# A change to a kernel

A Trainium2 kernel in raw Bass. Each change is traced through the code before it is run; then its result is given, and at the end why.

## The inputs

The reference program's inputs, by name, type and shape:

~~~text
x: float32 [4, 512, 128]
ctx_1024: float32 [4, 32, 128]
L0_attn_Wq: float32 [128, 128]
L0_attn_Wk: float32 [128, 128]
L0_attn_Wv: float32 [128, 128]
L0_attn_Wo: float32 [128, 128]
L0_attn_bo: float32 [128]
L0_xattn_Wq: float32 [128, 1024]
L0_xattn_bq: float32 [1024]
L0_xattn_Wk: float32 [128, 1024]
L0_xattn_bk: float32 [1024]
L0_xattn_Wv: float32 [128, 1024]
L0_xattn_bv: float32 [1024]
L0_xattn_Wo: float32 [1024, 128]
L0_xattn_bo: float32 [128]
L0_ffn_router_w: float32 [128, 8]
L0_ffn_gate_proj: float32 [8, 128, 352]
L0_ffn_up_proj: float32 [8, 128, 352]
L0_ffn_down_proj: float32 [8, 352, 128]
~~~

## The kernel

This version passes the check below. Parts that the changes do not touch are left out, as marked.

~~~python
from contextlib import ExitStack
import concourse.bass as bass
from concourse import mybir
F32 = mybir.dt.float32
BF16 = mybir.dt.bfloat16
F16 = mybir.dt.float16
I32 = mybir.dt.int32
ALU = mybir.AluOpType
ACT = mybir.ActivationFunctionType
AX = mybir.AxisListType
P = 128
B, T, D = 4, 512, 128
NTOK = B * T
NT = NTOK // P
TPB = T // P
H1, DH = 16, 8
H2, DX, M = 16, 64, 32
HM = H2 * M
BM = B * M
NPAIR = H2 // 2
KT4 = HM // P
E, F = 8, 352
NF = -(-F // P)
FP = NF * P
TOPK = 2
NPK = TOPK * NT
NSLOT = TOPK * NTOK // P + E - 1
UNR = 3
NIT = NSLOT // UNR
EPS_Z = 1e-6
EPS_LN = 1e-5
BIG = 1e30
assert NIT * UNR == NSLOT
C_ID = 0
C_TRI = C_ID + P
C_BLK = C_TRI + P
C_SEG = C_BLK + P
C_REV = C_SEG + P
C_IOTA = C_REV + P
C_ONES = C_IOTA + P
C_J128 = C_ONES + P
C_TOK = C_J128 + NSLOT
C_DUMMY = C_TOK + NPK
C_HALF = C_DUMMY + NSLOT
C_EPS = C_HALF + 16
C_NEG = C_EPS + 1
NCONST = C_NEG + 1
VWT_BANK = (1, 2, 4, 5)
VW_BANK = (6, 7, 1, 2)
B_ID, B_STRICT, B_ONE, B_MASK = 0, P, 2 * P, 3 * P
NCONSTB = B_MASK + HM
SEMS = """ld_x0 ld_x1 ld_wqkv ld_wo1 ld_router ld_const ld_tables ld_constb ld_ctx ld_wk ld_wv ld_wq ld_bias ld_wo2 ld_gu ld_dn ld_bo1
 kt_ps vt_ps kt_sb vt_sb g_ps g_sb c_ps c_hi c_r1 c_mid c_r2 c_split csT_ps csT_sb crow_zero crow_ld
 vwt_ps vwt_sb vw_ps vw_sb xb_ready
 qkv_ps er_ready v_ready feat kc_ready kq_ready den_ready z_ready kv_ready u0_ps u1_ps qu_ready intra_ready
 s_ps sblk_ready qt_ps qt_sb inter_ps comb_ready out_ready outT_ps oT_sb wo_ps y1_ready st1_ready var1_ready
 ve1_ready rs1_ready nb1_ready x1_ready x1t_ps x1t_sb sc_ps max_ready sd_ready exp_ready sum_ready rsm_ready pn_ready
 pt_ps pt_sb pv_ps y2_ready st2_ready var2_ready ve2_ready rs2_ready nb2_ready x2_ready x2_ld x2t_ps x2t_sb rt_ps
 logits_ready route e2_ready onehot_ready rank_ps rowsel_ready slot_ps src_ready texp_ready dst_ready gathered xgt_ps xgt_sb
 wb_ready gate_ps up_ps silu_ready a_ready down_ps y_ready z_first z_sum z_st dl_ready z_var z_ve z_rs z_nb zn_ready zn_last out_st""".split()
def decoder_layer(nc, xn, xT, wqkv, wo1, bo1, consts, constb, ctxT, wk, wv, wqT, biases, wo2, router,
                  wgu, wdn, out):
    x2_dram = nc.dram_tensor("x2_rows", (NTOK, D), F32, kind="Internal").ap()
    y_dram = nc.dram_tensor("expert_rows", (TOPK * NTOK + NSLOT * P, D), F32, kind="Internal").ap()
    with ExitStack() as ctx:
        def sb(name, shape, dt=F32):
            return ctx.enter_context(nc.sbuf_tensor(name, shape, dt))
        S = {n: ctx.enter_context(nc.semaphore(n)) for n in SEMS}
        xt_loaded = [ctx.enter_context(nc.semaphore(f"xt_loaded{c}")) for c in range(TPB)]
        x2_stored = [ctx.enter_context(nc.semaphore(f"x2_stored{c}")) for c in range(TPB)]
        y_ld = [ctx.enter_context(nc.semaphore(f"y_ld{g}")) for g in range(4)]
        xg_loaded = [ctx.enter_context(nc.semaphore(f"xg_loaded{c}")) for c in range(UNR)]
        y_scattered = [ctx.enter_context(nc.semaphore(f"y_scattered{c}")) for c in range(UNR)]
        c32 = sb("c32", [P, NCONST])
        cb = sb("cb", [P, NCONSTB], BF16)
        wqkv_sb = sb("wqkv_sb", [P, 3 * D])
        wo1_sb = sb("wo1_sb", [P, D])
        bo1_sb = sb("bo1_sb", [P, D])
        router_sb = sb("router_sb", [P, E])
        wgu_sb = sb("wgu_sb", [P, E * 2 * FP])
        wdn_sb = sb("wdn_sb", [P, E * NF * D])
        ident, tri = c32[:, C_ID:C_ID + P], c32[:, C_TRI:C_TRI + P]
        blockmask, segment = c32[:, C_BLK:C_BLK + P], c32[:, C_SEG:C_SEG + P]
        identb, strictb, onesb = cb[:, B_ID:B_ID + P], cb[:, B_STRICT:B_STRICT + P], cb[:, B_ONE:B_ONE + P]
        causalb = cb[:, B_MASK:B_MASK + HM]
        ctx_sb = sb("ctx_sb", [P, BM])
        early = sb("early", [P, 8 * H2 * DX])
        part = lambda k, n=1: early[:, k * H2 * DX:(k + n) * H2 * DX]
        wk_sb, wv_sb = part(0), part(1)
        wq_sb = part(2).rearrange("p (q d) -> p q d", q=NPAIR)
        wo2_sb = part(3).rearrange("p (q d) -> p q d", q=NPAIR)
        kT = part(4).rearrange("p (q m) -> p q m", q=NPAIR)
        vT = part(5).rearrange("p (q m) -> p q m", q=NPAIR)
        vwT = part(6, 2).rearrange("p (b m) -> p b m", b=B)
        yk = part(0, 4).rearrange("p (k n d) -> p k n d", k=TOPK, d=D)
        z = part(4, 2).rearrange("p (n d) -> p n d", d=D)
        zn = part(6, 2).rearrange("p (n d) -> p n d", d=D)
        bias_sb = sb("bias_sb", [P, 2 * NPAIR + H2 + 1])
        G = sb("G", [P, B, HM])
        VW = sb("VW", [P, B, KT4 * D])
        c_r = sb("c_r", [P, 2, H2])
        c_parts = sb("c_parts", [P, 3, H2], BF16)
        c_partsT = sb("c_partsT", [H2, 3, BM], BF16)
        crow = sb("crow", [P, H2, BM], BF16)
        x_all = sb("x_all", [P, NT, D])
        xb_all = sb("xb_all", [P, NT, D])
        xT_sb = sb("xT_sb", [P, TPB, P])
        ex = sb("ex", [P, 2, 2 * D])
        rl = sb("rl", [P, 2, 2 * D])
        vn = sb("vn", [P, 2, D])
        qk = sb("qk", [P, 2, 2 * D])
        kcum = sb("kcum", [P, D])
        kcq = sb("kcq", [P, D + H1])
        den = sb("den", [P, H1])
        Z = sb("Z", [P, H1])
        kv = sb("kv", [P, 2, DH * D])
        qu = sb("qu", [P, DH * D])
        intra = sb("intra", [P, D])
        osum = sb("osum", [P, D])
        on_t = sb("on_t", [P, D])
        sblk = sb("sblk", [P, D])
        qT = sb("qT", [P, P])
        oT = sb("oT", [P, P])
        y1 = sb("y1", [P, 2, D])
        st = sb("st", [P, 2, 6])
        mv1 = sb("mv1", [P, 2, 2])
        ve = sb("ve", [P, 4])
        negm = sb("negm", [P, 4])
# ... lines 129 to 143 left out
        x2_all = sb("x2_all", [P, NT, D])
# ... lines 145 to 155 left out
        wtop = sb("wtop", [P, TOPK, NT])
# ... lines 157 to 167 left out
        endcmp = sb("endcmp", [P, NSLOT, E])
        texp = sb("texp", [P, NSLOT])
        texpi = sb("texpi", [P, NSLOT], I32)
        rowsel = sb("rowsel", [P, NPK, P], F16)
        tilesel = sb("tilesel", [P, NPK, NSLOT], F16)
        sv = sb("sv", [P, 4, NSLOT])
        src_row = sb("src_row", [P, NSLOT], I32)
        dst_row = sb("dst_row", [P, NSLOT], I32)
        xg = sb("xg", [P, UNR, D])
        xgT = sb("xgT", [P, UNR, P])
        wb = part(4, 4)[:, 0:UNR * 2 * FP].rearrange("p (u f) -> p u f", u=UNR)
        sg = sb("sg", [P, UNR, FP])
        aT = sb("aT", [P, UNR, FP])
        yx = sb("yx", [P, UNR, D])
        stz = sb("stz", [P, NT, 6])
        mvz = sb("mvz", [P, NT, 2])
        vez = sb("vez", [P, NT])
        rsz = sb("rsz", [P, NT])
        negz = sb("negz", [P, NT])
        nbz = sb("nbz", [P, NT])
        ps = [ctx.enter_context(nc.psum_tensor(f"bank{i}", [P, 512], F32)) for i in range(8)]
        block = ctx.enter_context(nc.Block())
        def tile_steps(eng, step, lag):
            for c in range(TPB):
                step(0, c)
            with eng.Fori(1, B) as b:
                for c in range(TPB):
                    step(b, c)
            for c in range(lag):
                step(B, c)
        def on(b, c, lag):
            return not isinstance(b, int) or 0 <= TPB * b + c - lag < NT
        def cnt_of(b, c, lag):
            return TPB * b + (c - lag + 1)
        def carries(b, c, lag):
            k = c - lag
            return 3 * (b + k // TPB) + k % TPB
        def wait(eng, sem, v):
            if not isinstance(v, int) or v > 0:
                eng.wait_ge(sem, v)
        @block.sync
        def _(sp):
            x_rows = xn.rearrange("(n p) d -> p n d", p=P)
            sp.dma_start(xT_sb[:, 0, :], xT[:, 0:P]).then_inc(xt_loaded[0], 16)
            sp.dma_start(wqkv_sb[:], wqkv).then_inc(S["ld_wqkv"], 16)
            sp.dma_start(ctx_sb[:], ctxT).then_inc(S["ld_ctx"], 16)
            sp.dma_start(wk_sb, wk).then_inc(S["ld_wk"], 16)
            sp.dma_start(c32[:, 0:C_REV], consts[:, 0:C_REV]).then_inc(S["ld_const"], 16)
            sp.dma_start(bias_sb[:], biases).then_inc(S["ld_bias"], 16)
            sp.dma_start(wv_sb, wv).then_inc(S["ld_wv"], 16)
            sp.dma_start(wq_sb, wqT).then_inc(S["ld_wq"], 16)
            sp.dma_start(cb[:], constb).then_inc(S["ld_constb"], 16)
            sp.dma_start(wo2_sb, wo2).then_inc(S["ld_wo2"], 16)
            sp.dma_start(xT_sb[:, 1, :], xT[:, P:2 * P]).then_inc(xt_loaded[1], 16)
            sp.dma_start(wo1_sb[:], wo1).then_inc(S["ld_wo1"], 16)
            sp.dma_start(bo1_sb[:], bo1.partition_broadcast(P)).then_inc(S["ld_bo1"], 16)
            sp.dma_start(x_all[:, 0:TPB, :], x_rows[:, 0:TPB, :]).then_inc(S["ld_x0"], 16)
            sp.dma_start(c32[:, C_REV:NCONST], consts[:, C_REV:NCONST]).then_inc(S["ld_tables"], 16)
            for c in range(2, TPB):
                sp.dma_start(xT_sb[:, c, :], xT[:, c * P:(c + 1) * P]).then_inc(xt_loaded[c], 16)
            sp.dma_start(router_sb[:], router).then_inc(S["ld_router"], 16)
            sp.dma_start(x_all[:, TPB:, :], x_rows[:, TPB:, :]).then_inc(S["ld_x1"], 16)
            sp.wait_ge(S["csT_sb"], 1)
            sp.wait_ge(S["crow_zero"], 1)
            for k in range(3):
                sp.dma_start(crow[k:k + 1], c_partsT[:, k, :]).then_inc(S["crow_ld"], 16)
            sp.dma_start(wgu_sb[:], wgu).then_inc(S["ld_gu"], 16)
            sp.dma_start(wdn_sb[:], wdn).then_inc(S["ld_dn"], 16)
            def step(b, c):
                if not isinstance(b, int) or b < B - 1:
                    sp.wait_ge(S["qkv_ps"], cnt_of(b, c, 0))
                    sp.dma_start(xT_sb[:, c, :], xT[:, bass.ds((b + 1) * T + c * P, P)]).then_inc(xt_loaded[c], 16)
                if on(b, c, 4):
                    sp.wait_ge(S["x2_ready"], cnt_of(b, c, 4))
                    sp.dma_start(x2_dram[bass.ds((b - 1) * T + c * P, P), :],
                                 x2_ring[:, c, :]).then_inc(x2_stored[c], 16)
            for c in range(TPB):
                step(0, c)
            with sp.Fori(1, B - 1) as b:
                for c in range(TPB):
                    step(b, c)
            for b in (B - 1, B):
                for c in range(TPB):
                    step(b, c)
            for c in range(TPB):
                sp.wait_ge(x2_stored[c], 16 * (B + 1))
            sp.dma_start(x2_all[:], x2_dram.rearrange("(n p) d -> p n d", p=P)).then_inc(S["x2_ld"], 16)
            for k in range(UNR):
                sp.wait_ge(y_scattered[k], 16 * NIT)
            yv = y_dram[0:TOPK * NTOK, :].rearrange("(k n p) d -> p k n d", p=P, k=TOPK)
            for g in range(4):
                for k in range(TOPK):
                    sp.dma_start(yk[:, k, 4 * g:4 * g + 4, :], yv[:, k, 4 * g:4 * g + 4, :]).then_inc(y_ld[g], 16)
            ov = out.rearrange("(n p) d -> p n d", p=P)
            for g in range(4):
                sp.wait_ge(S["zn_ready"], g + 1)
                if g == 3:
                    sp.wait_ge(S["zn_last"], 1)
                sp.dma_start(ov[:, 4 * g:4 * g + 4, :], zn[:, 4 * g:4 * g + 4, :]).then_inc(S["out_st"], 16)
            sp.wait_ge(S["out_st"], 64)
        @block.tensor
        def _(pe):
            mm = nc.tensor.matmul
            def context_products():
                pe.wait_ge(S["ld_ctx"], 16)
                for w, bank, loaded, done in ((wk_sb, 4, "ld_wk", "kt_ps"), (wv_sb, 6, "ld_wv", "vt_ps")):
                    pe.wait_ge(S[loaded], 16)
                    for q in range(NPAIR):
                        last = mm(ps[bank + q // 4][:, (q % 4) * BM:(q % 4 + 1) * BM], w[:, q * P:(q + 1) * P],
                                  ctx_sb[:], start=True, stop=True)
                    last.then_inc(S[done], 1)
                pe.wait_ge(S["kt_sb"], 1)
                for q in range(NPAIR):
                    last = mm(ps[3][:, 2 * q:2 * q + 2], kT[:, q, :],
                              bias_sb[:, 2 * NPAIR + 2 * q:2 * NPAIR + 2 * q + 2], start=True, stop=True)
                last.then_inc(S["c_ps"], 1)
                def head_products(h, bank, w, t, done):
                    r = slice(DX * (h // NPAIR), DX * (h // NPAIR) + DX)
                    last = mm(ps[bank][:, (h % 4) * BM:(h % 4 + 1) * BM], w[r, h % NPAIR, :], t[r, h % NPAIR, :],
                              start=True, stop=True)
                    if h % 4 == 3:
                        last.then_inc(S[done], 1)
# ... lines 290 to 314 left out
            def step(b, c):
# ... lines 316 to 320 left out
                if on(b, c, 0):
# ... lines 322 to 325 left out
                    pe.wait_ge(xt_loaded[c], 16 * (b + 1))
                    mm(ps[0][:, 0:3 * D], xT_sb[:, c, :], wqkv_sb[:], start=True, stop=True).then_inc(S["qkv_ps"], 1)
                if on(b, c, 2):
                    pe.wait_ge(S["x1_ready"], n(2))
                    wait(pe, S["logits_ready"], n(5))
                    nc.tensor.transpose(ps[4][:, 2 * P:3 * P], x1[:, (c - 2) % TPB, :], ident).then_inc(S["x1t_ps"], 1)
                if on(b, c, 3):
                    pe.wait_ge(S["pn_ready"], n(3))
# ... lines 334 to 351 left out
                if on(b, c, 1):
                    pe.wait_ge(S["out_ready"], n(1))
                    nc.tensor.transpose(ps[7][:, 0:P], on_t[:], ident).then_inc(S["outT_ps"], 1)
                if on(b, c, 3):
                    pe.wait_ge(S["pt_sb"], n(3))
# ... lines 357 to 362 left out
                if on(b, c, 4):
                    pe.wait_ge(S["x2_ready"], n(4))
                    if not on(b, c, 2):
                        wait(pe, S["logits_ready"], n(5))
                    nc.tensor.transpose(ps[4][:, 0:P], x2_ring[:, c, :], ident).then_inc(S["x2t_ps"], 1)
                if on(b, c, 1):
                    pe.wait_ge(S["oT_sb"], n(1))
                    mm(ps[7][:, P:P + D], oT[:], wo1_sb[:], start=True, stop=True).then_inc(S["wo_ps"], 1)
                if on(b, c, 0) and carried:
                    pe.wait_ge(S["feat"], n(0))
                    pe.wait_ge(S["v_ready"], n(0))
                    nc.tensor.transpose(ps[0][:, 0:P], qk[:, c % 2, 0:D], ident).then_inc(S["qt_ps"], 1)
                if on(b, c, 4):
                    pe.wait_ge(S["x2t_sb"], n(4))
                    mm(ps[4][:, P:P + E], x2T[:], router_sb[:], start=True, stop=True).then_inc(S["rt_ps"], 1)
                def running_sum(k):
                    mm(ps[1 + k][:], tri, kv[:, c % 2, k * 512:(k + 1) * 512], start=True,
                       stop=True).then_inc(S[f"u{k}_ps"], 1)
                if first_batch and c == 0:
                    context_products()
# ... lines 383 to 387 left out
                if on(b, c, 0) and carried:
                    pe.wait_ge(S["qt_sb"], carries(b, c, 0))
                    wait(pe, S["y1_ready"], n(1))
                    mm(ps[7][:, 2 * P:2 * P + D], qT[:], sblk[:], start=True, stop=True).then_inc(S["inter_ps"], 1)
                if on(b, c, 0) and c < TPB - 1:
                    if not carried:
                        wait(pe, S["sblk_ready"], carries(b, c, 0))
                    mm(ps[3][:, 0:D], qk[:, c % 2, D:2 * D], vn[:, c % 2, :], start=c == 0, stop=True,
                       skip_group_check=True).then_inc(S["s_ps"], 1)
                if first_batch and c == 3:
                    pe.wait_ge(S["ld_router"], 16)
# ... lines 399 to 401 left out
            mm(ps[0][:, 0:P], strictb, hb, start=True, stop=True)
            mm(ps[0][:, P:2 * P], onesb, hb, start=True, stop=True).then_inc(S["rank_ps"], 1)
            for i in range(NPK):
                if i % 8 == 0:
# ... lines 406 to 411 left out
            def estep(i, u):
                has = lambda lag: not isinstance(i, int) or 0 <= UNR * i + u - lag < NSLOT
                n = lambda lag: UNR * i + (u - lag + 1)
                sl = lambda lag: (u - lag) % UNR
                if has(1):
                    pe.wait_ge(S["wb_ready"], n(1))
                    pe.wait_ge(S["xgt_sb"], n(1))
                    wait(pe, S["silu_ready"], n(2))
                    for k in range(NF):
                        last = mm(ps[0][:, k * P:(k + 1) * P], wb[:, sl(1), k * P:(k + 1) * P], xgT[:, sl(1), :],
                                  start=True, stop=True)
                    last.then_inc(S["gate_ps"], 1)
                if has(0):
                    pe.wait_ge(xg_loaded[u], 16 * (i + 1))
                    wait(pe, S["xgt_sb"], n(1))
                    nc.tensor.transpose(ps[4][:, 0:P], xg[:, u, :], ident).then_inc(S["xgt_ps"], 1)
                if has(1):
                    wait(pe, S["a_ready"], n(2))
                    for k in range(NF):
                        last = mm(ps[1][:, k * P:(k + 1) * P], wb[:, sl(1), FP + k * P:FP + (k + 1) * P],
                                  xgT[:, sl(1), :], start=True, stop=True)
                    last.then_inc(S["up_ps"], 1)
                if has(2):
                    ed = pe.value_load(texpi[0:1, bass.ds(UNR * i + (u - 2), 1)], min_val=0, max_val=E - 1)
                    pe.wait_ge(S["a_ready"], n(2))
                    wait(pe, S["y_ready"], n(3))
                    for k in range(NF):
                        last = mm(ps[3][:, 0:D], aT[:, sl(2), k * P:(k + 1) * P],
                                  wdn_sb[:, bass.ds(ed * (NF * D) + k * D, D)], start=k == 0, stop=k == NF - 1)
                    last.then_inc(S["down_ps"], 1)
            for i in range(2):
                for u in range(UNR):
                    estep(i, u)
            with pe.Fori(2, NIT) as i:
                for u in range(UNR):
                    estep(i, u)
            for u in range(3):
                estep(NIT, u)
        @block.scalar
        def _(ac):
            act_f = nc.scalar.activation
            def context_copies():
                for g in range(4):
                    ac.wait_ge(S["g_ps"], g + 1)
                    act_f(G[:, :, g * P:(g + 1) * P].rearrange("p b (h m) -> p h b m", m=M),
                          ps[4 + g][:].rearrange("p (h b m) -> p h b m", b=B, m=M), ACT.Copy).then_inc(S["g_sb"], 1)
                ac.wait_ge(S["csT_ps"], 1)
                act_f(c_partsT[:].rearrange("p k m -> p (k m)"), ps[3].bitcast(BF16)[0:H2, 0:3 * BM],
                      ACT.Copy).then_inc(S["csT_sb"], 1)
                for b in range(B):
                    ac.wait_ge(S["vw_ps"], b + 1)
                    act_f(VW[:, b, :], ps[VW_BANK[b]][:], ACT.Copy).then_inc(S["vw_sb"], 1)
            def step(b, c):
                n = lambda lag: cnt_of(b, c, lag)
                if on(b, c, 0):
                    s2 = c % 2
                    ac.wait_ge(S["qkv_ps"], n(0))
                    act_f(ex[:, s2, :], ps[0][:, 0:2 * D], ACT.Exp)
                    act_f(rl[:, s2, :], ps[0][:, 0:2 * D], ACT.Relu).then_inc(S["er_ready"], 1)
                if on(b, c, 2):
                    ac.wait_ge(S["x1t_ps"], n(2))
                    act_f(x1T[:], ps[4][:, 2 * P:3 * P], ACT.Copy).then_inc(S["x1t_sb"], 1)
                if on(b, c, 0):
                    act_f(vn[:, c % 2, :], ps[0][:, 2 * D:3 * D], ACT.Copy).then_inc(S["v_ready"], 1)
                if on(b, c, 3):
                    ac.wait_ge(S["pt_ps"], n(3))
                    act_f(pT[:], ps[6][:], ACT.Copy).then_inc(S["pt_sb"], 1)
                if on(b, c, 4):
                    ac.wait_ge(S["nb2_ready"], n(4))
                    ac.wait_ge(x2_stored[c], 16 * b)
                    act_f(x2_ring[:, c, :], y2[:, c % 2, :], ACT.Identity, bias=nb2[:, c % 2:c % 2 + 1],
                          scale=rs2[:, c % 2:c % 2 + 1]).then_inc(S["x2_ready"], 1)
                if on(b, c, 1):
                    ac.wait_ge(S["outT_ps"], n(1))
                    act_f(oT[:], ps[7][:, 0:P], ACT.Copy).then_inc(S["oT_sb"], 1)
                if on(b, c, 4):
                    ac.wait_ge(S["x2t_ps"], n(4))
                    act_f(x2T[:], ps[4][:, 0:P], ACT.Copy).then_inc(S["x2t_sb"], 1)
                if on(b, c, 0) and c > 0:
                    ac.wait_ge(S["qt_ps"], carries(b, c, 0))
                    act_f(qT[:], ps[0][:, 0:P], ACT.Copy).then_inc(S["qt_sb"], 1)
                if on(b, c, 2):
                    ac.wait_ge(S["sd_ready"], n(2))
                    act_f(pr[:, c % 2, :], pr[:, c % 2, :], ACT.Exp, scale=float(DX) ** -0.5).then_inc(S["exp_ready"], 1)
                if on(b, c, 1):
                    s2 = (c - 1) % 2
                    ac.wait_ge(S["nb1_ready"], n(1))
                    act_f(x1[:, (c - 1) % TPB, :], y1[:, s2, :], ACT.Identity, bias=nb1[:, s2:s2 + 1],
                          scale=rs1[:, s2:s2 + 1]).then_inc(S["x1_ready"], 1)
                if isinstance(b, int) and b == 0 and c == 0:
                    context_copies()
            tile_steps(ac, step, 4)
            ac.wait_ge(S["dl_ready"], 1)
            act_f(e2[:], dl[:], ACT.Exp).then_inc(S["e2_ready"], 1)
            ac.preload_act_table_set("silu_and_others")
            ac.wait_ge(S["texp_ready"], 1)
            ac.wait_ge(S["ld_gu"], 16)
            def estep(i, u):
                has = lambda lag: not isinstance(i, int) or 0 <= UNR * i + u - lag < NSLOT
                n = lambda lag: UNR * i + (u - lag + 1)
                if has(0):
                    e = ac.value_load(texpi[0:1, bass.ds(UNR * i + u, 1)], min_val=0, max_val=E - 1)
                    act_f(wb[:, u, :], wgu_sb[:, bass.ds(e * (2 * FP), 2 * FP)], ACT.Copy).then_inc(S["wb_ready"], 1)
                if has(1):
                    ac.wait_ge(S["gate_ps"], n(1))
                    wait(ac, S["a_ready"], n(4))
                    act_f(sg[:, (u - 1) % UNR, :], ps[0][:, 0:FP], ACT.Silu).then_inc(S["silu_ready"], 1)
                if has(0):
                    ac.wait_ge(S["xgt_ps"], n(0))
                    wait(ac, S["up_ps"], UNR * i + u - UNR + 1)
                    act_f(xgT[:, u, :], ps[4][:, 0:P], ACT.Copy).then_inc(S["xgt_sb"], 1)
            for i in range(2):
                for u in range(UNR):
                    estep(i, u)
            with ac.Fori(2, NIT) as i:
                for u in range(UNR):
                    estep(i, u)
            for u in range(3):
                estep(NIT, u)
            for q in range(4):
                ac.wait_ge(S["z_nb"], q + 1)
                for t in range(4 * q, 4 * q + (4 if q < 3 else 2)):
                    last = act_f(zn[:, t, :], z[:, t, :], ACT.Identity, bias=nbz[:, t:t + 1], scale=rsz[:, t:t + 1])
                last.then_inc(S["zn_ready"], 1)
        @block.gpsimd
        def _(pool):
            g = nc.gpsimd
            g.memset(crow[:], 0.0).then_inc(S["crow_zero"], 1)
            def first_residual(k, lo, hi):
                pool.wait_ge(S[f"ld_x{k}"], 16)
                pool.wait_ge(S["ld_bo1"], 16)
                g.tensor_tensor(xb_all[:, lo:hi, :], x_all[:, lo:hi, :], bo1_sb[:].unsqueeze(1).broadcast_to([P, hi - lo, D]),
                                ALU.add).then_inc(S["xb_ready"], 1)
            half = c32[:, C_HALF:C_HALF + 1]
            eps = c32[:, C_EPS:C_EPS + 1]
            neg1 = c32[:, C_NEG:C_NEG + 1]
            def normaliser(k, mv, rs, nb, s2, n):
                pool.wait_ge(S[f"var{k}_ready"], n)
                w = 2 * (k - 1) + s2
                g.tensor_tensor(negm[:, w:w + 1], mv[:, s2, 0:1], neg1, ALU.mult)
                g.tensor_tensor(ve[:, w:w + 1], mv[:, s2, 1:2], eps, ALU.add).then_inc(S[f"ve{k}_ready"], 1)
                pool.wait_ge(S[f"ve{k}_ready"], n)
                g.tensor_tensor(rs[:, s2:s2 + 1], ve[:, w:w + 1], half, ALU.pow).then_inc(S[f"rs{k}_ready"], 1)
                pool.wait_ge(S[f"rs{k}_ready"], n)
                g.tensor_tensor(nb[:, s2:s2 + 1], rs[:, s2:s2 + 1], negm[:, w:w + 1],
                                ALU.mult).then_inc(S[f"nb{k}_ready"], 1)
            def step(b, c):
                n = lambda lag: cnt_of(b, c, lag)
                if on(b, c, 0):
# ... lines 561 to 563 left out
                    g.tensor_tensor(kv[:, s2, :].rearrange("p (d h e) -> p d h e", d=DH, e=DH),
                                    qk[:, s2, D:2 * D].rearrange("p (d h) -> p d h", d=DH).unsqueeze(3)
                                    .broadcast_to([P, DH, H1, DH]),
                                    vn[:, s2, :].rearrange("p (h e) -> p h e", e=DH).unsqueeze(1)
                                    .broadcast_to([P, DH, H1, DH]), ALU.mult).then_inc(S["kv_ready"], 1)
                if isinstance(b, int) and b == 0 and c == 0:
                    first_residual(0, 0, TPB)
# ... lines 571 to 576 left out
                if on(b, c, 2):
                    s2 = (c - 2) % 2
                    pool.wait_ge(S["rsm_ready"], n(2))
                    g.tensor_tensor(pn[:, s2, :].rearrange("p (h m) -> p h m", m=M),
                                    pr[:, s2, :].rearrange("p (h m) -> p h m", m=M),
                                    rsm[:, s2, :].unsqueeze(2).broadcast_to([P, H2, M]), ALU.mult).then_inc(S["pn_ready"], 1)
                if on(b, c, 3):
                    normaliser(2, mv2, rs2, nb2, (c - 3) % 2, n(3))
# ... lines 585 to 588 left out
            for j in range(NSLOT + 6):
                if 0 <= j - 6:
                    t = j - 6
                    if t == 0:
                        pool.wait_ge(S["dst_ready"], 1)
                    pool.wait_ge(S["y_ready"], t + 1)
                    g.indirect_dma_start(y_dram, bass.IndirectOffsetOnAxis(ap=dst_row[:, t:t + 1], axis=0),
                                         yx[:, t % UNR, :], None).then_inc(y_scattered[t % UNR], 16)
                if j < NSLOT:
                    if j >= UNR:
# ... lines 599 to 602 left out
            for q in range(4):
                pool.wait_ge(S["z_var"], q + 1)
                sl = slice(4 * q, 4 * q + 4)
                g.tensor_tensor(vez[:, sl], mvz[:, sl, 1], eps.broadcast_to([P, 4]), ALU.add).then_inc(S["z_ve"], 1)
                pool.wait_ge(S["z_ve"], q + 1)
                g.tensor_tensor(rsz[:, sl], vez[:, sl], c32[:, C_HALF:C_HALF + 4], ALU.pow)
                g.tensor_tensor(negz[:, sl], mvz[:, sl, 0], neg1.broadcast_to([P, 4]), ALU.mult).then_inc(S["z_rs"], 1)
                pool.wait_ge(S["z_rs"], q + 1)
                g.tensor_tensor(nbz[:, sl], rsz[:, sl], negz[:, sl], ALU.mult).then_inc(S["z_nb"], 1)
        @block.vector
        def _(dv):
            v = nc.vector
            TT, TS, STT = v.tensor_tensor, v.tensor_scalar, v.scalar_tensor_tensor
            def context_copies():
# ... lines 617 to 627 left out
                dv.wait_ge(S["c_hi"], 1)
                TT(heads(c_r[:, 0, :]), c_all, heads(c_parts[:, 0, :]), ALU.subtract).then_inc(S["c_r1"], 1)
                dv.wait_ge(S["c_r1"], 1)
                v.tensor_copy(c_parts[:, 1, :], c_r[:, 0, :]).then_inc(S["c_mid"], 1)
                dv.wait_ge(S["c_mid"], 1)
                TT(c_r[:, 1, :], c_r[:, 0, :], c_parts[:, 1, :], ALU.subtract).then_inc(S["c_r2"], 1)
                dv.wait_ge(S["c_r2"], 1)
                v.tensor_copy(c_parts[:, 2, :], c_r[:, 1, :]).then_inc(S["c_split"], 1)
# ... lines 636 to 647 left out
            def step(b, c):
                n = lambda lag: cnt_of(b, c, lag)
                tile = lambda t, lag: t[:, bass.ds(TPB * b + (c - lag), 1), :]
                if on(b, c, 1):
                    dv.wait_ge(S["qu_ready"], n(1))
                    v.tensor_reduce(intra[:], qu[:].rearrange("p (d f) -> p f d", d=DH), AX.X, ALU.add).then_inc(S["intra_ready"], 1)
                if on(b, c, 0):
                    s2 = c % 2
                    dv.wait_ge(S["er_ready"], n(0))
                    STT(qk[:, s2, :], ex[:, s2, :], 1.0, rl[:, s2, :], ALU.min, ALU.add).then_inc(S["feat"], 1)
                if on(b, c, 1) and c > 0:
                    dv.wait_ge(S["s_ps"], carries(b, c, 0))
                    TT(sblk[:], ps[3][:, 0:D], blockmask, ALU.mult).then_inc(S["sblk_ready"], 1)
                if on(b, c, 1) and (c - 1) % TPB:
                    dv.wait_ge(S["intra_ready"], n(1))
# ... lines 663 to 696 left out
                if on(b, c, 1):
                    if isinstance(b, int) and b == 0:
                        dv.wait_ge(S["xb_ready"], min(c, 2))
                    dv.wait_ge(S["wo_ps"], n(1))
                    TT(y1[:, (c - 1) % 2, :].unsqueeze(1), ps[7][:, P:P + D].unsqueeze(1), tile(xb_all, 1),
                       ALU.add).then_inc(S["y1_ready"], 1)
                if on(b, c, 3):
                    dv.wait_ge(S["pv_ps"], n(3))
                    TT(y2[:, (c - 3) % 2, :], ps[6][:, 0:D], x1[:, (c - 3) % TPB, :], ALU.add).then_inc(S["y2_ready"], 1)
                if on(b, c, 1):
                    dv.wait_ge(S["y1_ready"], n(1))
                    v.bn_stats(st[:, 0, :], y1[:, (c - 1) % 2, :]).then_inc(S["st1_ready"], 1)
                if on(b, c, 0):
                    dv.wait_ge(S["den_ready"], n(0))
# ... lines 711 to 713 left out
                if on(b, c, 3):
                    dv.wait_ge(S["y2_ready"], n(3))
                    v.bn_stats(st[:, 1, :], y2[:, (c - 3) % 2, :]).then_inc(S["st2_ready"], 1)
                if on(b, c, 1):
                    v.bn_aggr(mv1[:, (c - 1) % 2, :], st[:, 0, :]).then_inc(S["var1_ready"], 1)
                if on(b, c, 3):
                    dv.wait_ge(S["st2_ready"], n(3))
                if on(b, c, 2):
                    s2 = (c - 2) % 2
                    dv.wait_ge(S["exp_ready"], n(2))
                    v.tensor_reduce(sm[:], pr[:, s2, :].rearrange("p (h m) -> p h m", m=M), AX.X, ALU.add).then_inc(S["sum_ready"], 1)
                if on(b, c, 3):
                    v.bn_aggr(mv2[:, (c - 3) % 2, :], st[:, 1, :]).then_inc(S["var2_ready"], 1)
                if on(b, c, 4):
                    dv.wait_ge(S["rt_ps"], n(4))
                    v.tensor_copy(tile(logits, 4), ps[4][:, P:P + E].unsqueeze(1)).then_inc(S["logits_ready"], 1)
                if on(b, c, 2):
                    dv.wait_ge(S["sum_ready"], n(2))
# ... lines 732 to 734 left out
                def q_times_sum(k):
                    dv.wait_ge(S[f"u{k}_ps"], n(0))
                    return TT(qu[:, 512 * k:512 * k + 512].rearrange("p (a e) -> p a e", e=DH),
                              ps[1 + k][:].rearrange("p (a e) -> p a e", e=DH),
                              qk[:, c % 2, 64 * k:64 * k + 64].unsqueeze(2).broadcast_to([P, 64, DH]), ALU.mult)
# ... lines 740 to 745 left out
            def then(ins):
                count[0] += 1
                ins.then_inc(S["route"], 1)
                dv.wait_ge(S["route"], count[0])
# ... lines 750 to 753 left out
            for k in range(TOPK):
# ... lines 755 to 760 left out
                if k == 0:
                    then(STT(l2nd[:], onehot[:, 0], -3e38, logits[:], ALU.mult, ALU.add))
            TT(hotb[:], onehot[:, 0], onehot[:, 1], ALU.add).then_inc(S["onehot_ready"], 1)
            TT(dl[:], top[:, 1, :], top[:, 0, :], ALU.subtract).then_inc(S["dl_ready"], 1)
            dv.wait_ge(S["rank_ps"], 1)
            totals = ps[0][:, P:2 * P].rearrange("p (n e) -> p e n", e=E)
# ... lines 767 to 790 left out
            for i in range(0, NPK, 8):
                TT(rowsel[:, i:i + 8, :], iota.unsqueeze(1).broadcast_to([P, 8, P]),
                   rowf[:, 0, i:i + 8].unsqueeze(2).broadcast_to([P, 8, P]), ALU.is_equal).then_inc(S["rowsel_ready"], 1)
            dv.wait_ge(S["slot_ps"], 1)
            table = sv[:, 0, :]
            then(v.tensor_copy(table, ps[1][:, 0:NSLOT]))
            then(STT(sv[:, 2, :], table, -1.0, table, ALU.mult, ALU.max))
            TS(src_row[:], sv[:, 2, :], 1.0, -1.0, ALU.max, ALU.add).then_inc(S["src_ready"], 1)
            TS(sv[:, 1, :], sv[:, 2, :], 1.0, -1.0, ALU.max, ALU.add)
            then(TT(endcmp[:], c32[:, C_J128:C_J128 + NSLOT].unsqueeze(2).broadcast_to([P, NSLOT, E]),
                    scan[:, :, NT - 1].unsqueeze(1).broadcast_to([P, NSLOT, E]), ALU.is_ge))
            TS(sv[:, 2, :], table, 0.0, float(NTOK), ALU.is_lt, ALU.mult)
            then(v.tensor_reduce(texp[:], endcmp[:], AX.X, ALU.add))
            TS(texpi[:], texp[:], float(E - 1), None, ALU.min).then_inc(S["texp_ready"], 1)
            STT(sv[:, 3, :], table, 0.0, c32[:, C_DUMMY:C_DUMMY + NSLOT], ALU.is_equal, ALU.mult)
            then(TT(sv[:, 1, :], sv[:, 1, :], sv[:, 2, :], ALU.add))
            TT(dst_row[:], sv[:, 1, :], sv[:, 3, :], ALU.add).then_inc(S["dst_ready"], 1)
            dv.wait_ge(S["e2_ready"], 1)
            then(TS(wtop[:, 1, :], e2[:], 1.0, None, ALU.add))
            then(v.reciprocal(wtop[:, 0, :], wtop[:, 1, :]))
            then(TT(wtop[:, 1, :], wtop[:, 0, :], e2[:], ALU.mult))
            def estep(i, u):
                has = lambda lag: not isinstance(i, int) or 0 <= UNR * i + u - lag < NSLOT
                n = lambda lag: UNR * i + (u - lag + 1)
                sl = (u - 1) % UNR
                if has(3):
                    dv.wait_ge(S["down_ps"], n(3))
                    wait(dv, y_scattered[u], 16 * (i - 1))
                    v.tensor_copy(yx[:, u, :], ps[3][:, 0:D]).then_inc(S["y_ready"], 1)
                if has(1):
                    dv.wait_ge(S["silu_ready"], n(1))
                    dv.wait_ge(S["up_ps"], n(1))
                    wait(dv, S["down_ps"], UNR * i + (u - 1) - UNR + 1)
                    TT(aT[:, sl, :], sg[:, sl, :], ps[1][:, 0:FP], ALU.mult).then_inc(S["a_ready"], 1)
            for i in range(2):
                for u in range(UNR):
                    estep(i, u)
            with dv.Fori(2, NIT) as i:
                for u in range(UNR):
                    estep(i, u)
            for u in range(3):
                estep(NIT, u)
            dv.wait_ge(S["x2_ld"], 16)
            for q in range(4):
                tiles = range(4 * q, 4 * q + 4)
                dv.wait_ge(y_ld[q], 32)
                for t in tiles:
                    last = STT(z[:, t, :], yk[:, 0, t, :], wtop[:, 0, t:t + 1], x2_all[:, t, :], ALU.mult, ALU.add)
                last.then_inc(S["z_first"], 1)
                dv.wait_ge(S["z_first"], q + 1)
                for t in tiles:
                    last = STT(z[:, t, :], yk[:, 1, t, :], wtop[:, 1, t:t + 1], z[:, t, :], ALU.mult, ALU.add)
                last.then_inc(S["z_sum"], 1)
                dv.wait_ge(S["z_sum"], q + 1)
                for t in tiles:
                    last = v.bn_stats(stz[:, t, :], z[:, t, :])
                last.then_inc(S["z_st"], 1)
                dv.wait_ge(S["z_st"], q + 1)
                for t in tiles:
                    last = v.bn_aggr(mvz[:, t, :], stz[:, t, :])
                last.then_inc(S["z_var"], 1)
            dv.wait_ge(S["z_rs"], 4)
            for t in range(NT - 2, NT):
                last = TS(zn[:, t, :], z[:, t, :], mvz[:, t, 0:1], rsz[:, t:t + 1], ALU.subtract, ALU.mult)
            last.then_inc(S["zn_last"], 1)
def layout(inputs):
    import numpy as np
    a = {k: np.asarray(v) for k, v in inputs.items()}
    x = a["x"].reshape(NTOK, D)
    dh = lambda w: w.reshape(D, H1, DH).transpose(0, 2, 1).reshape(D, D)
    wqkv = np.concatenate([dh(a["L0_attn_Wq"]), dh(a["L0_attn_Wk"]), a["L0_attn_Wv"]], axis=1)
    pairs = lambda w: w.reshape(-1, 2, NPAIR, DX).transpose(0, 2, 1, 3).reshape(-1, H2 * DX)
    two = lambda v: pairs(v).reshape(NPAIR, P).T
    bq = np.zeros((2, DX, NPAIR, 2), a["L0_xattn_bq"].dtype)
    for t in range(2):
        bq[t, :, :, t] = two(a["L0_xattn_bq"]).reshape(2, DX, NPAIR)[t]
    biases = np.concatenate([two(a["L0_xattn_bk"]), two(a["L0_xattn_bv"]), bq.reshape(P, H2),
                             a["L0_xattn_bo"].reshape(D, 1)], axis=1)
    dn = a["L0_ffn_down_proj"]
    wdn = np.zeros((E, FP, D), dn.dtype)
    wdn[:, :F] = dn
    wdn = wdn.reshape(E, NF, P, D).transpose(2, 0, 1, 3)
    wgu = np.zeros((D, E, 2, FP), dn.dtype)
    wgu[:, :, 0, :F] = a["L0_ffn_gate_proj"].transpose(1, 0, 2)
    wgu[:, :, 1, :F] = a["L0_ffn_up_proj"].transpose(1, 0, 2)
    i, j = np.arange(P)[:, None], np.arange(P)[None, :]
    c = np.zeros((P, NCONST), np.float32)
    c[:, C_ID:C_ID + P] = i == j
    c[:, C_TRI:C_TRI + P] = i <= j
    c[:, C_BLK:C_BLK + P] = (i % H1) == (j // DH)
    c[:, C_SEG:C_SEG + P] = (j % H1) != 0
    c[:, C_REV:C_REV + P] = E - j % E
    c[:, C_IOTA:C_IOTA + P] = j
    c[:, C_ONES:C_ONES + P] = 1
    c[:, C_J128:C_J128 + NSLOT] = P * np.arange(NSLOT)
    kn = np.arange(NPK)[None, :]
    c[:, C_TOK:C_TOK + NPK] = (P * (kn % NT) + i + 1) * np.where(kn < NT, 1, -1)
    c[:, C_DUMMY:C_DUMMY + NSLOT] = TOPK * NTOK + P * np.arange(NSLOT) + i
    c[:, C_HALF:C_HALF + 16] = -0.5
    c[:, C_EPS] = EPS_LN
    c[:, C_NEG] = -1
    cb = np.zeros((P, NCONSTB), np.float32)
    cb[:, B_ID:B_ID + P] = i == j
    cb[:, B_STRICT:B_STRICT + P] = i < j
    cb[:, B_ONE:B_ONE + P] = 1
    cb[:, B_MASK:B_MASK + HM] = np.where(np.arange(HM)[None, :] % M > i, -BIG, 0)
    return {
        "xn": x, "xT": x.T, "wqkv": wqkv, "wo1": a["L0_attn_Wo"], "bo1": a["L0_attn_bo"].reshape(D),
        "consts": c, "constb": cb.astype(mybir.dt.np(BF16)), "ctxT": a["ctx_1024"].reshape(BM, D).T,
        "wk": pairs(a["L0_xattn_Wk"]), "wv": pairs(a["L0_xattn_Wv"]),
        "wqT": pairs(a["L0_xattn_Wq"]).T.reshape(NPAIR, P, D).transpose(1, 0, 2), "biases": biases,
        "wo2": pairs(a["L0_xattn_Wo"].T).T.reshape(NPAIR, P, D).transpose(1, 0, 2), "router": a["L0_ffn_router_w"],
        "wgu": wgu.reshape(D, E * 2 * FP), "wdn": wdn.reshape(P, E * NF * D),
    }
def kernel(**inputs):
# ... lines 906 to 910 left out
    for name, value in layout(inputs).items():
        value = np.ascontiguousarray(value)
        arrays[f"in_{name}"] = value
        args.append(nc.dram_tensor(f"in_{name}", value.shape, mybir.dt.from_np(value.dtype), kind="ExternalInput").ap())
    out = nc.dram_tensor("out_rows", (NTOK, D), F32, kind="ExternalOutput").ap()
# ... lines 916 to 919 left out
~~~

## The check

Each version is built for the chip and then run in the instruction-level simulator with its race detector on. The run must end, and the outputs must be finite and agree with the reference within bounds. A version can fail by a data race, a semaphore race, a deadlock, NaN or inf, wrong values, a read of memory that it has not written, or a refusal by the build. The simulator fills memory that was never written with NaN and refuses most reads of bytes that still belong to an earlier tile.

## Change 1, to the kernel above

~~~diff
--- before.py
+++ after.py
@@ -45,6 +45,7 @@
 C_EPS = C_HALF + 16
 C_NEG = C_EPS + 1
 NCONST = C_NEG + 1
+Z_BANK = (None, 5, 6, 7)
 VWT_BANK = (1, 2, 4, 5)
 VW_BANK = (6, 7, 1, 2)
 B_ID, B_STRICT, B_ONE, B_MASK = 0, P, 2 * P, 3 * P
@@ -57,7 +58,7 @@
  ve1_ready rs1_ready nb1_ready x1_ready x1t_ps x1t_sb sc_ps max_ready sd_ready exp_ready sum_ready rsm_ready pn_ready
  pt_ps pt_sb pv_ps y2_ready st2_ready var2_ready ve2_ready rs2_ready nb2_ready x2_ready x2_ld x2t_ps x2t_sb rt_ps
  logits_ready route e2_ready onehot_ready rank_ps rowsel_ready slot_ps src_ready texp_ready dst_ready gathered xgt_ps xgt_sb
- wb_ready gate_ps up_ps silu_ready a_ready down_ps y_ready z_first z_sum z_st dl_ready z_var z_ve z_rs z_nb zn_ready zn_last out_st""".split()
+ wb_ready gate_ps up_ps silu_ready a_ready down_ps y_ready diag_ready z_first z_sum0 z_sum z_st dl_ready z_var z_ve z_rs z_nb zn_ready zn_last out_st""".split()
 def decoder_layer(nc, xn, xT, wqkv, wo1, bo1, consts, constb, ctxT, wk, wv, wqT, biases, wo2, router,
                   wgu, wdn, out):
     x2_dram = nc.dram_tensor("x2_rows", (NTOK, D), F32, kind="Internal").ap()
@@ -93,7 +94,7 @@
         vT = part(5).rearrange("p (q m) -> p q m", q=NPAIR)
         vwT = part(6, 2).rearrange("p (b m) -> p b m", b=B)
         yk = part(0, 4).rearrange("p (k n d) -> p k n d", k=TOPK, d=D)
-        z = part(4, 2).rearrange("p (n d) -> p n d", d=D)
+        z0 = part(4)[:, 0:4 * D].rearrange("p (n d) -> p n d", d=D)
         zn = part(6, 2).rearrange("p (n d) -> p n d", d=D)
         bias_sb = sb("bias_sb", [P, 2 * NPAIR + H2 + 1])
         G = sb("G", [P, B, HM])
@@ -104,6 +105,7 @@
         crow = sb("crow", [P, H2, BM], BF16)
         x_all = sb("x_all", [P, NT, D])
         xb_all = sb("xb_all", [P, NT, D])
+        diag = (x_all, xb_all)
         xT_sb = sb("xT_sb", [P, TPB, P])
         ex = sb("ex", [P, 2, 2 * D])
         rl = sb("rl", [P, 2, 2 * D])
@@ -186,6 +188,7 @@
         negz = sb("negz", [P, NT])
         nbz = sb("nbz", [P, NT])
         ps = [ctx.enter_context(nc.psum_tensor(f"bank{i}", [P, 512], F32)) for i in range(8)]
+        z_of = lambda t: z0[:, t, :] if t < 4 else ps[Z_BANK[t // 4]][:, t % 4 * D:(t % 4 + 1) * D]
         block = ctx.enter_context(nc.Block())
         def tile_steps(eng, step, lag):
             for c in range(TPB):
@@ -261,8 +264,8 @@
             ov = out.rearrange("(n p) d -> p n d", p=P)
             for g in range(4):
                 sp.wait_ge(S["zn_ready"], g + 1)
-                if g == 3:
-                    sp.wait_ge(S["zn_last"], 1)
+                if g >= 2:
+                    sp.wait_ge(S["zn_last"], g - 1)
                 sp.dma_start(ov[:, 4 * g:4 * g + 4, :], zn[:, 4 * g:4 * g + 4, :]).then_inc(S["out_st"], 16)
             sp.wait_ge(S["out_st"], 64)
         @block.tensor
@@ -447,6 +450,18 @@
                     estep(i, u)
             for u in range(3):
                 estep(NIT, u)
+            pe.wait_ge(S["x2_ld"], 16)
+            for q in range(1, 4):
+                mm(ps[Z_BANK[q]][:], ident, x2_all[:, 4 * q:4 * q + 4, :].rearrange("p n d -> p (n d)"),
+                   start=True, stop=False)
+            for q in range(1, 4):
+                if q == 1:
+                    pe.wait_ge(S["diag_ready"], 4)
+                pe.wait_ge(y_ld[q], 32)
+                for t in range(4 * q, 4 * q + 4):
+                    for k in range(TOPK):
+                        last = mm(z_of(t), diag[k][:, t, :], yk[:, k, t, :], start=False, stop=t % 4 == 3 and k == TOPK - 1)
+                last.then_inc(S["z_sum"], 1)
         @block.scalar
         def _(ac):
             act_f = nc.scalar.activation
@@ -530,8 +545,8 @@
                 estep(NIT, u)
             for q in range(4):
                 ac.wait_ge(S["z_nb"], q + 1)
-                for t in range(4 * q, 4 * q + (4 if q < 3 else 2)):
-                    last = act_f(zn[:, t, :], z[:, t, :], ACT.Identity, bias=nbz[:, t:t + 1], scale=rsz[:, t:t + 1])
+                for t in range(4 * q, 4 * q + (4 if q < 2 else 2)):
+                    last = act_f(zn[:, t, :], z_of(t), ACT.Identity, bias=nbz[:, t:t + 1], scale=rsz[:, t:t + 1])
                 last.then_inc(S["zn_ready"], 1)
         @block.gpsimd
         def _(pool):
@@ -822,37 +837,48 @@
                     dv.wait_ge(S["up_ps"], n(1))
                     wait(dv, S["down_ps"], UNR * i + (u - 1) - UNR + 1)
                     TT(aT[:, sl, :], sg[:, sl, :], ps[1][:, 0:FP], ALU.mult).then_inc(S["a_ready"], 1)
+            def weight_diagonals(k, half):
+                t = slice(half * (NT // 2), (half + 1) * (NT // 2))
+                shape = [P, NT // 2, P]
+                TT(diag[k][:, t, :], ident.unsqueeze(1).broadcast_to(shape),
+                   wtop[:, k, t].unsqueeze(2).broadcast_to(shape), ALU.mult).then_inc(S["diag_ready"], 1)
             for i in range(2):
                 for u in range(UNR):
                     estep(i, u)
+                    if UNR * i + u < 4:
+                        weight_diagonals((UNR * i + u) // 2, (UNR * i + u) % 2)
             with dv.Fori(2, NIT) as i:
                 for u in range(UNR):
                     estep(i, u)
             for u in range(3):
                 estep(NIT, u)
             dv.wait_ge(S["x2_ld"], 16)
+            dv.wait_ge(y_ld[0], 32)
+            for t in range(4):
+                last = STT(z0[:, t, :], yk[:, 0, t, :], wtop[:, 0, t:t + 1], x2_all[:, t, :], ALU.mult, ALU.add)
+            last.then_inc(S["z_first"], 1)
+            dv.wait_ge(S["z_first"], 1)
+            for t in range(4):
+                last = STT(z0[:, t, :], yk[:, 1, t, :], wtop[:, 1, t:t + 1], z0[:, t, :], ALU.mult, ALU.add)
+            last.then_inc(S["z_sum0"], 1)
             for q in range(4):
                 tiles = range(4 * q, 4 * q + 4)
-                dv.wait_ge(y_ld[q], 32)
+                if q == 0:
+                    dv.wait_ge(S["z_sum0"], 1)
+                else:
+                    dv.wait_ge(S["z_sum"], q)
                 for t in tiles:
-                    last = STT(z[:, t, :], yk[:, 0, t, :], wtop[:, 0, t:t + 1], x2_all[:, t, :], ALU.mult, ALU.add)
-                last.then_inc(S["z_first"], 1)
-                dv.wait_ge(S["z_first"], q + 1)
-                for t in tiles:
-                    last = STT(z[:, t, :], yk[:, 1, t, :], wtop[:, 1, t:t + 1], z[:, t, :], ALU.mult, ALU.add)
-                last.then_inc(S["z_sum"], 1)
-                dv.wait_ge(S["z_sum"], q + 1)
-                for t in tiles:
-                    last = v.bn_stats(stz[:, t, :], z[:, t, :])
+                    last = v.bn_stats(stz[:, t, :], z_of(t))
                 last.then_inc(S["z_st"], 1)
                 dv.wait_ge(S["z_st"], q + 1)
                 for t in tiles:
                     last = v.bn_aggr(mvz[:, t, :], stz[:, t, :])
                 last.then_inc(S["z_var"], 1)
-            dv.wait_ge(S["z_rs"], 4)
-            for t in range(NT - 2, NT):
-                last = TS(zn[:, t, :], z[:, t, :], mvz[:, t, 0:1], rsz[:, t:t + 1], ALU.subtract, ALU.mult)
-            last.then_inc(S["zn_last"], 1)
+            for q in range(2, 4):
+                dv.wait_ge(S["z_rs"], q + 1)
+                for t in range(4 * q + 2, 4 * q + 4):
+                    last = TS(zn[:, t, :], z_of(t), mvz[:, t, 0:1], rsz[:, t:t + 1], ALU.subtract, ALU.mult)
+                last.then_inc(S["zn_last"], 1)
 def layout(inputs):
     import numpy as np
     a = {k: np.asarray(v) for k, v in inputs.items()}
~~~

### Trace

1. The diff, hunk by hunk.
- `Z_BANK = (None, 5, 6, 7)`: group q of four tiles maps to PSUM bank 5, 6 or 7.
- New semaphores `diag_ready` and `z_sum0`.
- `z` becomes `z0`, the first 512 columns of `part(4)`, tiles 0 to 3.
- `diag = (x_all, xb_all)` reuses two SBUF tensors.
- `z_of(t)` gives `z0` for t < 4, else 128 columns of a bank.
- SP: stores of groups 2 and 3 wait `zn_last` 1 and 2.
- PE: three seed matmuls, then accumulating matmuls that increment `z_sum`.
- ACT: normalises four tiles for q = 0, 1 and two tiles for q = 2, 3, from `z_of(t)`.
- DVE: `weight_diagonals` in expert steps 0 to 3; group 0 summed in SBUF; `bn_stats` on `z_of(t)`; the final `TS` for q = 2, 3.

2. Counts. `diag_ready` gets four increments, from steps 0 to 3: (k, half) = (0,0), (0,1), (1,0), (1,1). PE waits for 4. `z_sum` gets three increments from PE; DVE waits 1, 2, 3 for q = 1, 2, 3. `z_first` and `z_sum0` get one each, and each wait is for 1. `zn_last` gets two; SP waits `g - 1`, so 1 at g = 2 and 2 at g = 3. `z_st`, `z_var`, `z_rs`, `z_nb` and `zn_ready` keep four each. Each new semaphore has one incrementing engine. Every wait is reachable.

3. Is there a cycle? PE's tail waits `x2_ld`, `diag_ready` and `y_ld[q]`. `y_ld` follows SP's waits on `y_scattered` at 16·13 = 208, which follow `y_ready` from DVE's expert loop, which needs only `down_ps` from PE's expert loop, earlier in PE's stream. The chain runs forward: PE `z_sum`, DVE `z_var`, Pool `z_nb`, ACT `zn_ready`, SP.

4. Are `x_all` and `xb_all` free for the diagonals? `xb_all` was last read by DVE in `TT(y1..., tile(xb_all, 1), ...)`, followed by `dv.wait_ge(S["y1_ready"], n(1))`. `x_all` was read by Pool in `first_residual`, which increments `xb_ready`; DVE waits `min(c, 2)` for b = 0, reaching 2 at c = 2. That covers both calls and, through `ld_x{k}`, both loads. The second call is in left-out lines. The input `wtop[:, 1, :]` is closed by `then(...)`, which waits on `route`.

5. Arithmetic. `diag[k][:, t, :]` holds `wtop[p, k, t]` at (p, p), so `diag.T @ yk` scales row p by its weight. `ident.T @ x2_all[...]` copies four tiles into 512 fp32 columns, exactly one bank. The Trainium skill, "PSUM — Partial Sum Buffer", states that a first matmul clears the written-bits over the bank and sets them on what it writes, and that later ones without the flag add where the bit is set. Each seed writes all 128 partitions and 512 columns, so tile 4 (bank 5, columns 0:128) through tile 15 (bank 7, columns 384:512) receive x2 + w0·y0 + w1·y1. The same page says matmuls complete in program order, so the increment on the last matmul of a group covers the group and its seed.

6. Are banks 5 to 7 free for the seeds? The expert phase uses banks 0, 1, 3 and 4. Bank 7's last readers are ACT (`oT_sb`, waited by PE) and DVE (`y1_ready`). Bank 6's are ACT (`pt_sb`) and DVE (`y2_ready`). All precede `x2_ready` of tile 15, which precedes `x2_ld`, the seeds' wait. Some uses of bank 5 lie in left-out lines and cannot be traced. While DVE reads bank 5 after `z_sum` 1, PE writes bank 6, and for q = 2 PE writes bank 7; the banks differ.

7. Does `z0` overlap `wb`? `wb` spans 3·768 = 2304 columns from `part(4)`, so it covers `z0` and the first 256 columns of `zn`. PE's last read of `wb` is the up matmul of slot 38, which DVE waits for with `up_ps` at 39 before writing `z0`. ACT and the final `TS` write `zn` later still. The overlap is ordered.

8. ACT on groups 0 and 1. ACT waits `z_nb` q + 1, which follows `z_var` q + 1, which follows `dv.wait_ge(S["z_st"], q + 1)`. So DVE's `bn_stats` reads of group q are complete before ACT reads it. For q = 1 ACT reads bank 5 (tiles 4 to 7), and DVE's later work reads banks 6 and 7 only. Bank 5 has one user at a time.

9. Who reads bank 6 for q = 2? ACT: `ac.wait_ge(S["z_nb"], 3)`, then tiles 8 and 9, columns 0:128 and 128:256. DVE: `dv.wait_ge(S["z_rs"], 3)`, then tiles 10 and 11, columns 256:384 and 384:512. Both span all 128 partitions.

10. Does anything order these two? DVE's waits before the `TS` are `z_sum`, `z_st` and `z_rs`; none is incremented by ACT in this phase, and DVE never waits `zn_ready`. ACT's only wait is `z_nb`, incremented by Pool, and `zn_last` is waited only by SP. Pool increments `z_rs` to 3 and, one small instruction later, `z_nb` to 3. Neither engine's read follows the other's completion.

11. The last trip, q = 3. DVE waits `z_rs` 4 and reads bank 7, tiles 14 and 15. ACT waits `z_nb` 4 and reads bank 7, tiles 12 and 13. Both are released by consecutive Pool instructions, so overlap in time is likely, and the missing order holds on every schedule. Before the change the same split read `z` in SBUF, where two reads do not conflict; now the data are in PSUM.

12. Do disjoint columns or read-only access help? The Trainium skill, "PSUM — Partial Sum Buffer", states that any two engines on one bank and 32-partition quadrant collide, a ScalarE read against a VectorE read included, whether they touch the same bytes or disjoint columns; only a different quadrant or bank is clean. Here all four quadrants are shared. This is a PSUM bank conflict in bank 6 and again in bank 7.

13. Remaining places. `bn_stats`, `TS` and `act_f` each take one PSUM tensor input, with pointer scalars in SBUF. `mvz` read by `TS` is ordered through `z_var` and `z_rs`. The stores cover all tiles: group 2 needs `zn_ready` 3 (tiles 8, 9) and `zn_last` 1 (tiles 10, 11). The removed `y_ld[q]` waits for q ≥ 1 move to PE, now the only reader of those tiles. No SBUF or PSUM space is added.

14. Weighing. Counts, seeds, reuse of `x_all`, `xb_all` and `part(4)`, and the sums all close on printed lines. The one open fault is the unordered pair of ACT and DVE reads of bank 6 (tiles 8, 9 against 10, 11), repeated on bank 7. It is structural, so the forecast is a data race of the PSUM bank conflict kind, first met at group 2.

Verdict before the run: it fails with a data race (chance of passing: 22 in 100).

### Result

The version failed with a data race.

~~~text
PsumBankConflict: PSUM bank conflict (core 0): Activation READ(bank6) and the earlier DVE READ(bank6) both use PSUM bank 6, partitions 0-31, and nothing orders them: the earlier instruction is DVE instruction #530 and engine Activation is only synchronized with DVE instructions through #520.
Prior Instruction I-2898 : DVE TensorScalarPtr out=[dt.float32@early_set+7552:[[8192, 128], [1, 128]]] in=[dt.float32@bank6_set+384:[[512, 128], [1, 128]], dt.float32@mvz_set+22:[[32, 128], [1, 1]], dt.float32@rsz_set+11:[[16, 128], [1, 1]]] op0=AluOpType.subtract reverse0=False op1=AluOpType.mult reverse1=False apply_transpose=False is_tensor_scalar_addr=False is_scalar_tensor_tensor=False is_tensor_tensor_scan=False negate_second_output=False  update:S[zn_last]++1
Current Instruction I-1664 : ACT Activation wait:S[z_nb]>=3 out=[dt.float32@early_set+7168:[[8192, 128], [1, 128]]] in=[dt.float32@bank6_set:[[512, 128], [1, 128]], dt.float32@nbz_set+8:[[16, 128], [1, 1]], dt.float32@rsz_set+8:[[16, 128], [1, 1]], 0] func=ActivationFunctionType.Identity 
~~~

## Trying a fix

Steps 9 to 11 found it: `I-2898` is DVE's `TS` of tile 11, offset 384 of bank 6, and `I-1664` is ACT's read of tile 8 behind `z_nb` 3. A repair can order the pair, here and on bank 7; a DVE wait on `zn_ready` does both.

~~~diff
--- before.py
+++ after.py
@@ -877,4 +877,5 @@
             for q in range(2, 4):
                 dv.wait_ge(S["z_rs"], q + 1)
+                dv.wait_ge(S["zn_ready"], q + 1)
                 for t in range(4 * q + 2, 4 * q + 4):
                     last = TS(zn[:, t, :], z_of(t), mvz[:, t, 0:1], rsz[:, t:t + 1], ALU.subtract, ALU.mult)
~~~

`zn_ready` reaches 3 on ACT's read of tile 9 and 4 on its read of tile 13, so DVE's `TS` on each bank starts after ACT has left it. ACT waits only for `z_nb`, which needs no `zn_last`, so no cycle forms. The four increments come from ACT in order. The failing run already got past the seeds and `bn_stats`; what remains open is the values at the end. Chance of passing: 92 in 100.

The patched version passed the check.

The pass confirms that DVE's wait on `zn_ready` orders the final reads of banks 6 and 7 in the simulator; the patched version was not run on a chip. It cures the fault and adds no more order than the shared banks need. It gives up the overlap of the two engines' halves in groups 2 and 3. ACT waiting on `zn_last` before its reads there would order them too.

## Why change 1 failed

The rule comes from the Trainium skill, "PSUM — Partial Sum Buffer": two engines may not use one bank and quadrant at the same time, even for two reads of disjoint columns. The original kernel split group 3 the same way, protected because `z` lay in SBUF.

By that page, a chip raises `PSUM_COLLISION` when the reads overlap in time, and colliding reads mostly return wrong data (not run).

The trace in hindsight. Steps 9, 10 and 12 decided it.

Step 3 has one false phrase, "needs only `down_ps` from PE's expert loop". DVE's loop also waits `up_ps` from PE, `silu_ready` from ACT and `y_scattered`. The finding of no cycle stands. Step 10's list of DVE's waits is incomplete: `x2_ld`, `y_ld[0]`, `z_first` and `z_sum0` also come before the `TS` in this phase. ACT increments none of them, so its finding stands.

The second conflict, bank 7 in step 11, was not reported, since the run stopped at bank 6; the patched version orders that pair too.

Step 4 (the second `first_residual` call) and step 6 (bank 5) rested on left-out lines, so step 14 is wrong that the seeds and the reuse of `x_all` all close on printed lines. The patched version keeps the diagonals and the bank 5 seed and passes, which settles both for the simulator only.

To carry over. When data move from SBUF to PSUM and their readers are split between ScalarE and VectorE, list for each bank and quadrant which engines read or write it, and check that a semaphore orders them. Disjoint columns and read-only access give no protection there.
